# A change to a kernel

A Trainium2 kernel in Tile for eight cores. Each change is traced through the code before it is run; then its result is given, and at the end why.

## The inputs

From the reference program:

~~~python
kernel_name = 'mk_vit_tower_postln_d1_tok_img768_r4_ac5911'
~~~

The reference program's inputs, by name, type and shape, before any split over the cores:

~~~text
x: bfloat16 [32, 64, 64, 3]
L0_tok_W: bfloat16 [768, 192]
L0_tok_b: bfloat16 [192]
L0_tok_pos_emb: bfloat16 [16, 192]
L0_attn_Wq: bfloat16 [192, 192]
L0_attn_bq: bfloat16 [192]
L0_attn_Wk: bfloat16 [192, 192]
L0_attn_bk: bfloat16 [192]
L0_attn_Wv: bfloat16 [192, 192]
L0_attn_bv: bfloat16 [192]
L0_attn_Wout: bfloat16 [192, 192]
L0_attn_bout: bfloat16 [192]
L0_ffn_W1: bfloat16 [8, 192, 768]
L0_ffn_b1: bfloat16 [8, 768]
L0_ffn_W2: bfloat16 [8, 768, 192]
L0_ffn_b2: bfloat16 [8, 192]
L0_ffn_Wr: bfloat16 [192, 8]
L0_ffn_br: bfloat16 [8]
~~~

## The kernel

This version passes the check below.

~~~python
import numpy as np
import concourse.bass as bass
from concourse import mybir
from concourse.libnrt import PhysicalAddress, get_dma_mask_from_physical, logical_to_physical_core_id
BF = mybir.dt.bfloat16
F32 = mybir.dt.float32
AF = mybir.ActivationFunctionType
ALU = mybir.AluOpType
AX = mybir.AxisListType
ALLC = ("core_a", "core_b", "hbm")
GROUPS = [list(range(8))]
BANK = 2048
def input_shard_spec():
    return {
        "x": (None, ("core_a", "core_b"), "hbm", None),
        "L0_tok_pos_emb": (ALLC, None),
        "L0_ffn_W1": (ALLC, None, None),
        "L0_ffn_b1": (ALLC, None),
        "L0_ffn_W2": (ALLC, None, None),
    }
WARM = [18, 9]
def _consts():
    c = np.zeros((128, 18), np.float32)
    p = np.arange(128)
    c[:, 0] = (p // 16) % 2 == 0
    c[:, 1] = (p // 16) % 2 == 1
    c[:, 2:18] = (p[:, None] % 16) == np.arange(16)[None, :]
    return c
def _halves(src, dst):
    mask = get_dma_mask_from_physical(src, dst)
    bits = [e for e in range(16) if mask >> e & 1]
    n = len(bits) // 2
    return [sum(1 << e for e in bits[n * h : n * h + n]) for h in range(2)]
def _gather(cc, arm, outs, src):
    rank = arm.logical % 8
    chip = [
        logical_to_physical_core_id(arm.logical - rank + r, arm.node_id_4, trn_type="TRN2") for r in range(8)
    ]
    to = PhysicalAddress.from_phys(chip[0], node_id=arm.node_id_4)
    n = src.shape[0] // 2
    cc.remote_dma_fused(
        [
            bass.RemoteDMATransfer(
                dma_engine_mask=mask,
                srcs=[src[n * w : n * w + n, :]],
                dsts=[bass.Dst(outs[rank // 4][:, rank % 4, w, :], rid=to.rid, pnc=to.pnc, write_sem=cc.sems[rank // 4].sem)],
            )
            for w, mask in enumerate(_halves(chip[rank], chip[0]))
        ]
    )
    if rank == 0:
        for h in range(2):
            inc = sum(m.bit_count() for c in chip[4 * h : 4 * h + 4] for m in _halves(c, chip[0]))
            cc.wait_inc(cc.sems[h], inc, acquire=[outs[h][:]])
def _bf16(v):
    bits = np.array([v], np.float32).view(np.uint32) & np.uint32(0xFFFF0000)
    return float(bits.view(np.float32)[0])
def kernel(tc, ins, outs):
    nc = tc.nc
    ET = mybir.EngineType
    consts = nc.inline_tensor(_consts(), name="consts")
    with tc.sbuf_pool(name="sb", bufs=1) as sb, tc.psum_pool(name="ps", bufs=1) as ps:
        with tc.manual_schedule(engines={ET.PE, ET.Activation, ET.DVE, ET.Pool}):
            _emit(tc, nc, ins, outs, consts, sb, ps)
def _emit(tc, nc, ins, outs, consts, sb, ps):
    def S(name, shape, dt=BF):
        return sb.tile(shape, dt, name=name)
    def P(name, shape, bank, dt=F32):
        return ps.tile(shape, dt, name=name, offset=bank * BANK)
    cst = S("cst", [128, 18], F32)
    ident = S("ident", [128, 128])
    X = S("X", [128, 4, 2, 48])
    Wtok = S("Wtok", [99, 4, 2, 192])
    xT = S("xT", [99, 2, 4, 64])
    Wnat = [S(f"Wnat{i}", [96, 2, 193 if i == 3 else 192]) for i in range(4)]
    WT = [S(f"WT{i}", [97, 2, 192]) for i in range(4)]
    Wr = S("Wr", [128, 2, 8])
    brr = S("brr", [64, 8])
    W1a = S("W1a", [128, 768])
    W1b = S("W1b", [128, 768])
    b1p = S("b1p", [128, 768])
    ones = S("ones", [128, 512])
    W2 = S("W2", [128, 6, 192])
    b2r = S("b2r", [128, 192])
    names = ["L0_attn_Wk", "L0_attn_Wq", "L0_attn_Wv", "L0_attn_Wout"]
    bnames = ["L0_attn_bk", "L0_attn_bq", "L0_attn_bv", "L0_attn_bout"]
    def ldW(i):
        nc.sync.dma_start(out=Wnat[i][:, :, 0:192], in_=ins[names[i]].rearrange("(t p) e -> p t e", p=96))
    nc.sync.dma_start(out=X[:].rearrange("p r w c -> p (r w c)"), in_=ins["x"].rearrange("i (g r) w c -> (i g) (r w c)", g=4))
    ldW(1)
    Wtd = ins["L0_tok_W"].rearrange("(g p r) e -> p g (r e)", g=4, r=2)
    for g in (0, 2):
        nc.sync.dma_start(out=Wtok[0:96, g : g + 2].rearrange("p g r e -> p g (r e)"), in_=Wtd[:, g : g + 2])
    ldW(0)
    ldW(2)
    nc.sync.dma_start(out=cst[:], in_=consts[:, :])
    nc.sync.dma_start(out=WT[0][96:97, 1, :], in_=ins[bnames[0]][:].unsqueeze(0))
    ldW(3)
    W1d = ins["L0_ffn_W1"][0]
    nc.sync.dma_start(out=W1a[:], in_=W1d[0:128, :])
    nc.sync.dma_start(out=W1b[0:64, :], in_=W1d[128:192, :])
    nc.sync.dma_start(out=W1b[64:128, :], in_=W1d[128:192, :])
    nc.sync.dma_start(out=W2[:], in_=ins["L0_ffn_W2"][0].rearrange("(p k) d -> p k d", k=6))
    C3 = S("C3", [96, 2, 192])
    nc.vector.memset(ident[:], 0.0)
    nc.vector.memset(xT[96:99, 1, 3, :], 1.0)
    nc.gpsimd.dma_start(out=Wtok[96:98, 3, 1, :], in_=ins["L0_tok_pos_emb"][:, :])
    nc.gpsimd.dma_start(out=Wtok[98:99, 3, 1, :], in_=ins["L0_tok_b"][:].unsqueeze(0))
    nc.gpsimd.affine_select(
        out=ident[:], in_=ident[:], compare_op=ALU.not_equal, fill=1.0, base=0, pattern=[[-1, 128]], channel_multiplier=1
    )
    nc.gpsimd.tensor_copy(
        xT[96:98, 1, 3, :].rearrange("p (w i) -> p w i", w=2), ident[96:98, 96:98].unsqueeze(2).to_broadcast([2, 2, 32])
    )
    for i in (1, 2):
        nc.gpsimd.dma_start(out=WT[i][96:97, 1, :], in_=ins[bnames[i]][:].unsqueeze(0))
    hT = S("hT", [97, 2, 64])
    attnT = S("attnT", [97, 2, 64])
    hsA = S("hsA", [128, 64])
    hsB = S("hsB", [128, 64])
    everyA = [S(f"everyA{h}", [128, 8, 32]) for h in range(2)]
    everyB = S("everyB", [128, 8, 64])
    Vx = S("Vx", [128, 6, 4, 17])
    Wx = S("Wx", [128, 320])
    farS = S("farS", [128, 128])
    econst = S("econst", [64, 8], F32)
    junk = S("junk", [128, 128])
    nc.vector.memset(junk[:], 0.0)
    dps = [P(f"dp{b}", [128, 128], b) for b in (3, 1, 0, 5)]
    def warm(n, w=0, cols=128):
        for _ in range(n):
            nc.tensor.matmul(dps[w][0:cols], junk[:, 0:cols], junk[:], start=True, stop=True)
    nc.vector.memset(hT[96:97, 1, :], 1.0)
    nc.vector.memset(attnT[96:97, 1, :], 1.0)
    nc.vector.memset(Vx[:], 0.0)
    for g in range(4):
        nc.vector.memset(Vx[32 * g : 32 * g + 32, :, g, 16], 1.0)
    nc.vector.memset(ones[:], 1.0)
    A = S("A", [128, 8, 16])
    nc.vector.memset(A[64:128], 0.0)
    nc.vector.memset(C3[:], -1.0 / 64)
    nc.gpsimd.affine_select(
        out=C3[:], in_=C3[:], compare_op=ALU.not_equal, fill=191.0 / 64, base=0, pattern=[[96, 2], [-1, 192]], channel_multiplier=1
    )
    nc.vector.memset(farS[:], 1e29)
    nc.gpsimd.affine_select(
        out=farS[:], in_=farS[:], compare_op=ALU.not_equal, fill=0.0, base=0, pattern=[[-1, 128]], channel_multiplier=1
    )
    nc.gpsimd.dma_start(
        out=Wnat[3][:, :, 192:193], in_=ins[bnames[3]].rearrange("(t p o) -> p t o", t=2, o=1), allow_slow_non_contiguous=True
    )
    nc.gpsimd.dma_start(out=b2r[:], in_=ins["L0_ffn_b2"][:, :].unsqueeze(1).to_broadcast([8, 16, 192]))
    nc.gpsimd.dma_start(out=Wr[:, 0, :], in_=ins["L0_ffn_Wr"][0:128, :])
    nc.gpsimd.dma_start(out=Wr[0:64, 1, :], in_=ins["L0_ffn_Wr"][128:192, :])
    nc.gpsimd.dma_start(out=brr[:], in_=ins["L0_ffn_br"][:].unsqueeze(0).to_broadcast([64, 8]))
    outr = [S(f"outr{h}", [32, 4, 2, 192]) for h in range(2)]
    for h in range(2):
        nc.gpsimd.memset(outr[h][:], 0.0)
    maskS = cst[0:96, 0:2]
    maskD = cst[0:64, 2:18]
    nc.scalar.preload_act_table_set("exp_and_friends")
    nc.scalar.copy(b1p[:].rearrange("p (a b) -> p a b", a=6), junk[:].unsqueeze(1).to_broadcast([128, 6, 128]))
    nc.sync.dma_start(out=b1p[0:1, :], in_=ins["L0_ffn_b1"][:, :])
    warm(WARM[0])
    X2 = [S(f"X2{w}", [128, 192]) for w in range(2)]
    xps = [P(f"xps{r}", [96, 2, 128], r, BF) for r in range(2)]
    for w in range(2):
        nc.vector.tensor_copy(X2[w][:].rearrange("p (r c) -> p r c", r=4), X[:, :, w, :])
    for r in range(2):
        for w in range(2):
            for c in range(0, 96, 32):
                nc.tensor.transpose(xps[r][c : c + 32, w, :], X2[w][:, r + 2 * c : r + 2 * c + 63 : 2], ident[:])
    for g in (0, 2):
        for r in range(2):
            src = xps[r][:].rearrange("p w (i g) -> p g w i", g=4)[:, g : g + 2]
            dst = xT[0:96, r, g : g + 2].rearrange("p g (w i) -> p g w i", w=2)
            if r == 1:
                nc.scalar.copy(dst, src)
            else:
                nc.vector.tensor_copy(dst, src)
    epsc = S("epsc", [128, 2])
    nc.vector.memset(epsc[:], 0.0)
    for col, left in enumerate((np.sqrt(192 * 9e-5), np.sqrt(192 * 1e-5))):
        for row in (0, 32, 64):
            part = _bf16(left)
            nc.vector.memset(epsc[row : row + 1, col : col + 1], part)
            left -= part
    nc.vector.memset(Wx[:], 0.0)
    nc.vector.memset(econst[:], float(np.e))
    def wtrans(i, tiles, blocks=((0, 0), (0, 1), (1, 0), (1, 1))):
        for ti, to in blocks:
                for c in range(0, 96, 32):
                    nc.tensor.transpose(
                        tiles(ti, to)[c : c + 32],
                        Wnat[i][:, to, ti * 96 + c : ti * 96 + c + 32],
                        ident[0:96, 0:96],
                    )
    def kk(t):
        return 96 + t
    wq = P("wq", [96, 2, 192], 6, BF)
    wk0 = P("wk0", [96, 192], 5, BF)
    wk1 = [P(f"wk1{i}", [96, 96], (6, 0)[i], BF) for i in range(2)]
    wv = P("wv", [96, 2, 192], 3, BF)
    wo = P("wo", [97, 2, 192], 4)
    wtrans(1, lambda ti, to: wq[:, ti, to * 96 : to * 96 + 96])
    nc.scalar.copy(WT[1][0:96], wq[:])
    hps = [P("hps0", [96, 64], 2), P("hps1", [96, 64], 7)]
    order = [(g, r) for gg in (0, 2) for r in (0, 1) for g in (gg, gg + 1)]
    def emb(t, i):
        g, r = order[i]
        n = 99 if i == 7 else 96
        for c in range(0, 96, 32):
            nc.tensor.matmul(
                hps[t][c : c + 32, :],
                Wtok[0:n, g, r, t * 96 + c : t * 96 + c + 32],
                xT[0:n, r, g, :],
                start=i == 0,
                stop=i == 7,
            )
    for i in (0, 2, 4):
        for t in range(2):
            emb(t, i)
            emb(t, i + 1)
    for i in (6, 7):
        for t in range(2):
            emb(t, i)
    nc.vector.tensor_copy(hT[0:96, 0, :], hps[0][:])
    nc.scalar.copy(hT[0:96, 1, :], hps[1][:])
    wtrans(0, lambda ti, to: wk1[to] if ti else wk0[:, to * 96 : to * 96 + 96])
    nc.scalar.copy(WT[0][0:96, 0], wk0[:])
    for to in range(2):
        nc.vector.tensor_copy(WT[0][0:96, 1, to * 96 : to * 96 + 96], wk1[to][:])
    kps = [P(f"kps{t}", [96, 64], (0, 2)[t]) for t in range(2)]
    qps = [P(f"qps{t}", [96, 64], (1, 4)[t]) for t in range(2)]
    qTm = [S(f"qTm{t}", [96, 2, 64]) for t in range(2)]
    kT = [S(f"kT{t}", [96, 64]) for t in range(2)]
    def proj(i, dst):
        for to in range(2):
            for t in range(2):
                for c in range(0, 96, 32):
                    nc.tensor.matmul(
                        dst[to][c : c + 32],
                        WT[i][0 : kk(t), t, to * 96 + c : to * 96 + c + 32],
                        hT[0 : kk(t), t, :],
                        start=t == 0,
                        stop=t == 1,
                    )
    proj(1, [qps[0][:], qps[1][:]])
    for t in range(2):
        nc.vector.tensor_tensor(
            out=qTm[t][:],
            in0=qps[t][:].unsqueeze(1).to_broadcast([96, 2, 64]),
            in1=maskS.unsqueeze(2).to_broadcast([96, 2, 64]),
            op=ALU.mult,
        )
    wtrans(2, lambda ti, to: wv[:, ti, to * 96 : to * 96 + 96], ((0, 0),))
    proj(0, [kps[0][:], kps[1][:]])
    wtrans(2, lambda ti, to: wv[:, ti, to * 96 : to * 96 + 96], ((0, 1), (1, 0), (1, 1)))
    for t in range(2):
        nc.scalar.copy(kT[t][:], kps[t][:])
    nc.vector.tensor_copy(WT[2][0:96], wv[:])
    def vproj():
        for hh in range(2):
            for t in range(2):
                nc.tensor.matmul(
                    vps[hh][64 * hh : 64 * hh + 64, :],
                    hT[0 : kk(t), t, :],
                    WT[2][0 : kk(t), t, hh * 96 : hh * 96 + 96],
                    start=t == 0,
                    stop=t == 1,
                )
    vps = [P(f"vps{i}", [128, 96], (2, 0)[i]) for i in range(2)]
    rps = P("rps", [64, 193], 3)
    sps = P("sps", [128, 3, 512], 5)
    for hh in range(2):
        for w in range(2):
            g = 2 * hh + w
            for j in range(3):
                for p in range(2):
                    nc.tensor.matmul(
                        sps[32 * g : 32 * g + 32, j, 32 * p : 32 * p + 32],
                        qTm[hh][32 * j : 32 * j + 32, p, 32 * w : 32 * w + 32],
                        kT[hh][32 * j : 32 * j + 32, 32 * w : 32 * w + 32],
                        start=True,
                        stop=True,
                    )
    vproj()
    for t in range(2):
        nc.tensor.matmul(rps[:, 0:192], hT[0:96, t, :], C3[:, t, :], start=t == 0, stop=False)
    nc.tensor.matmul(rps[:, 192:193], ones[:, 0:64], epsc[:, 0:1], start=False, stop=False)
    for ti in range(2):
        for to in range(2):
            nc.tensor.matmul(
                wo[:, ti, :], Wnat[3][:, to, ti * 96 : ti * 96 + 97], C3[:, to, :], start=to == 0, stop=to == 1
            )
    sview = sps[:, :, 0:64].rearrange("p j (s k) -> p s j k", s=2)
    smax = [S(f"smax{i}", [128, 3], F32) for i in range(2)]
    sd = [S(f"sd{i}", [128, 3, 32], F32) for i in range(2)]
    E = [S(f"E{i}", [128, 96]) for i in range(2)]
    PT = [S(f"PT{i}", [128, 96]) for i in range(2)]
    avp = [P(f"avp{i}", [96, 4, 17], i) for i in range(2)]
    rec = [S(f"rec{i}", [96, 4], F32) for i in range(2)]
    an = S("an", [96, 4, 2, 16])
    def vcopy(eng, g):
        eng(Vx[32 * g : 32 * g + 32, :, g, 0:16], vps[g // 2][32 * g : 32 * g + 32, :].rearrange("p (h d) -> p h d", d=16))
    for i in range(2):
        nc.vector.tensor_reduce(out=smax[i][:], in_=sview[:, i], axis=AX.X, op=ALU.max)
    for i in range(2):
        nc.vector.tensor_tensor(
            out=sd[i][:], in0=sview[:, i], in1=smax[i][:].unsqueeze(2).to_broadcast([128, 3, 32]), op=ALU.subtract
        )
    vcopy(nc.scalar.copy, 0)
    vcopy(nc.scalar.copy, 1)
    vcopy(nc.vector.tensor_copy, 3)
    for i in range(2):
        nc.scalar.activation(E[i][:], sd[i][:].rearrange("p j k -> p (j k)"), AF.Exp, scale=0.25)
    vcopy(nc.scalar.copy, 2)
    nc.scalar.copy(WT[3][:], wo[:])
    nc.scalar.preload_act_table_set("abs_reciprocal_sqrt_and_small")
    warm(WARM[1], 1)
    for i in range(2):
        nc.vector.transpose(PT[i][:], E[i][:])
    for i in range(2):
        for j in range(3):
            nc.tensor.matmul(
                avp[i][32 * j : 32 * j + 32], PT[i][:, 32 * j : 32 * j + 32], Vx[:, 2 * j + i, :, :], start=True, stop=True
            )
    far = P("far", [128, 128], 2)
    nc.tensor.matmul(far[:], farS[:], ident[:], start=True, stop=True)
    rps2 = P("rps2", [64, 192], 7)
    for t in range(2):
        nc.tensor.matmul(rps2[:], hT[0:96, t, :], C3[:, t, :], start=t == 0, stop=False)
    fps = [P(f"fps{k}", [128, 512], (5, 6, 4, 7, 2, 3)[k]) for k in range(6)]
    b1v = b1p[:].rearrange("d (p k) -> d k p", k=6)
    def bias(k):
        nc.tensor.matmul(fps[k][:], b1v[:, k, :], ones[:], start=True, stop=False)
    bias(0)
    bias(1)
    for i in range(2):
        nc.vector.reciprocal(rec[i][:], avp[i][:, :, 16])
    for i, lo, hi in ((0, 0, 4), (1, 0, 2), (1, 2, 4)):
        nc.vector.tensor_tensor(
            out=an[:, lo:hi, i, :],
            in0=avp[i][:, lo:hi, 0:16],
            in1=rec[i][:, lo:hi].unsqueeze(2).to_broadcast([96, hi - lo, 16]),
            op=ALU.mult,
        )
    for t in range(2):
        nc.vector.transpose(attnT[0:96, t, :], an[:, 2 * t : 2 * t + 2].rearrange("p g s d -> p (g s d)"))
    for dst in (rps, rps2):
        for t in range(2):
            for c in (0, 32):
                nc.tensor.matmul(
                    dst[c : c + 32, 0:192], attnT[0 : kk(t), t, c : c + 32], WT[3][0 : kk(t), t, :], start=False, stop=t == 1
                )
    bias(2)
    def meansq(src, nm, scale=1.0):
        sq = S("sq" + nm, [64, 193])
        ss = S("ss" + nm, [64, 1], F32)
        nc.scalar.activation(sq[:], src, AF.Square, scale=scale, accum_out=ss[:])
        return ss
    rc = S("rc", [64, 192])
    dg = S("dg", [64, 64])
    ss = meansq(rps[:], "a", 192**-0.5)
    nc.scalar.activation(dg[:], far[0:64, 0:64], AF.Abs_reciprocal_sqrt, bias=ss[:])
    nc.vector.tensor_copy(rc[:], rps2[:])
    tpA = P("tpA", [128, 64], 1)
    tpB = P("tpB", [128, 64], 0)
    nc.tensor.matmul(tpA[:], rc[:, 0:128], dg[:], start=True, stop=True)
    nc.tensor.matmul(tpB[0:64, :], rc[:, 128:192], dg[:], start=True, stop=True)
    nc.tensor.matmul(tpB[64:128, :], rc[:, 128:192], dg[:], start=True, stop=True)
    nc.scalar.copy(hsA[:], tpA[:])
    nc.vector.tensor_copy(hsB[:], tpB[:])
    nc.scalar.preload_act_table_set("gelu_apprx_tanh_and_others")
    with tc.collective(
        replica_groups=GROUPS, shared_outs=[everyA[0][:], everyA[1][:], everyB[:]], sems=3, stream="x"
    ) as cc:
        for i, (e, h) in enumerate(((everyA[0], hsA[:, 0:32]), (everyA[1], hsA[:, 32:64]), (everyB, hsB[:]))):
            inc = cc.remote_dma_broadcast_einops(e[:], h, remote_sem=cc.sems[i], repeat="R p f -> S p R f")
        for i, e in enumerate((everyA[0], everyA[1], everyB)):
            cc.wait_inc(cc.sems[i], inc, acquire=[e[:]])
    w2m = S("w2m", [128, 7], F32)
    W2c = S("W2c", [128, 6, 192])
    b2c = S("b2c", [128, 192])
    nc.vector.reduce_sum(w2m[:, 0:3], W2[:, 0:3], axis=AX.X)
    bias(3)
    lps = P("lps", [64, 8], 1)
    nc.tensor.matmul(lps[:], hsA[:], Wr[:, 0, :], start=True, stop=False)
    nc.tensor.matmul(lps[:], hsB[0:64, :], Wr[0:64, 1, :], start=False, stop=True)
    bias(4)
    bias(5)
    lg = S("lg", [64, 8], F32)
    top = S("top", [64, 8], F32)
    ld = S("ld", [64, 8], F32)
    ee = S("ee", [64, 8], F32)
    esum = S("esum", [64, 1], F32)
    erec = S("erec", [64, 1], F32)
    gm = S("gm", [64, 8], F32)
    nc.vector.tensor_tensor(out=lg[:], in0=lps[:], in1=brr[:], op=ALU.add)
    nc.vector.max(top[:], lg[:])
    nc.vector.tensor_scalar(out=ld[:], in0=lg[:], scalar1=top[:, 0:1], scalar2=None, op0=ALU.subtract)
    nc.gpsimd.tensor_tensor(out=ee[:], in0=econst[:], in1=ld[:], op=ALU.pow)
    nc.vector.reduce_sum(w2m[:, 3:6], W2[:, 3:6], axis=AX.X)
    nc.vector.reduce_sum(w2m[:, 6:7], b2r[:], axis=AX.X)
    nc.vector.tensor_scalar(out=w2m[:], in0=w2m[:], scalar1=1.0 / 192, scalar2=None, op0=ALU.mult)
    for k in range(6):
        nc.vector.tensor_scalar(out=W2c[:, k, :], in0=W2[:, k, :], scalar1=w2m[:, k : k + 1], scalar2=None, op0=ALU.subtract)
    nc.vector.reduce_sum(esum[:], ee[:], axis=AX.X)
    nc.vector.reciprocal(erec[:], esum[:])
    nc.vector.scalar_tensor_tensor(out=gm[:], in0=lg[:], scalar=top[:, 1:2], in1=ee[:], op0=ALU.is_ge, op1=ALU.mult)
    nc.vector.scalar_tensor_tensor(
        out=A[0:64],
        in0=gm[:].unsqueeze(2).to_broadcast([64, 8, 16]),
        scalar=erec[:],
        in1=maskD.unsqueeze(1).to_broadcast([64, 8, 16]),
        op0=ALU.mult,
        op1=ALU.mult,
    )
    nc.vector.tensor_scalar(out=b2c[:], in0=b2r[:], scalar1=w2m[:, 6:7], scalar2=None, op0=ALU.subtract)
    Wf = S("Wf", [128, 64])
    hid = S("hid", [128, 6, 512])
    pieces = ((0, 1), (2,), (3,))
    ysb = [S(f"ysb{i}", [128, len(p), 192]) for i, p in enumerate(pieces)]
    z = [S(f"z{i}", [128, len(p), 192]) for i, p in enumerate(pieces)]
    where = {m: (i, p.index(m)) for i, p in enumerate(pieces) for m in p}
    yps = [P(f"yps{m}", [128, 192], (0, 1, 5, 6)[m]) for m in range(4)]
    W1av = W1a[:].rearrange("d (p k) -> d k p", k=6)
    W1bv = W1b[:].rearrange("d (p k) -> d k p", k=6)
    def passA(k, h):
        nc.tensor.matmul(
            fps[k][:].rearrange("p (s w i) -> p s w i", s=8, w=2)[:, :, h, :], W1av[:, k, :], everyA[h][:], start=False, stop=k >= 2 and h == 1
        )
    def passB(pr):
        for i in range(2):
            h = slice(64 * i, 64 * i + 64)
            nc.tensor.matmul(fps[2 * pr + i][:], W1bv[h, 2 * pr + i, :], everyB[h], start=False, stop=pr == 0)
    def gelu(k):
        nc.scalar.activation(
            hid[:, k, :].rearrange("p (m s a) -> p s m a", m=4, s=8),
            fps[k][:].rearrange("p (s m a) -> p s m a", s=8, m=4),
            AF.Gelu_apprx_tanh,
        )
    def ffn2(k, ms=range(4)):
        for m in ms:
            nc.tensor.matmul(yps[m][:], hid[:, k, m * 128 : m * 128 + 128], W2c[:, k, :], start=k == 0, stop=k == 5)
    for h in range(2):
        for k in range(2):
            passA(k, h)
    passB(0)
    gelu(0)
    gelu(1)
    passB(1)
    passB(2)
    for k in (2, 3, 4):
        passA(k, 0)
        passA(k, 1)
        gelu(k)
    ffn2(0)
    passA(5, 0)
    passA(5, 1)
    gelu(5)
    ffn2(1)
    ffn2(2)
    wps2 = P("wps2", [128, 64], 4)
    nc.tensor.matmul(wps2[:], A[:].rearrange("p r a -> p (r a)"), ident[:, 0:64], start=True, stop=True)
    nc.vector.tensor_copy(Wf[:], wps2[:])
    nc.vector.tensor_copy(
        Wx[:].rearrange("p (m x) -> p m x", m=4)[:, :, 0:16], wps2[:].rearrange("p (m a) -> p m a", m=4)
    )
    for m in range(4):
        for k in (3, 4, 5):
            ffn2(k, [m])
        i, o = where[m]
        if m % 2 == 0:
            nc.vector.tensor_copy(ysb[i][:, o, :], yps[m][:])
        else:
            nc.scalar.copy(ysb[i][:, o, :], yps[m][:])
    nc.scalar.preload_act_table_set("abs_reciprocal_sqrt_and_small")
    cps = P("cps", [64, 193], 7)
    nc.tensor.matmul(cps[:, 0:192], dg[:], rc[:], start=True, stop=False)
    nc.tensor.matmul(cps[:, 192:193], ones[:, 0:64], epsc[:, 1:2], start=False, stop=False)
    nc.tensor.matmul(cps[:, 0:192], Wf[:], b2c[:], start=False, stop=False)
    with tc.collective(replica_groups=GROUPS, shared_outs=[t[:] for t in z], sems=len(pieces), stream="x") as cc:
        for i in range(len(pieces)):
            inc = cc.remote_dma_broadcast_einops(
                z[i][:], ysb[i][:], remote_sem=cc.sems[i], rearrange="R (S a) m c -> S (R a) m c"
            )
        for i in range(len(pieces)):
            cc.wait_inc(cc.sems[i], inc, acquire=[z[i][:]])
    for y in ysb:
        nc.gpsimd.memset(y[0:1, 0, 0:1], 0.0)
    for m in range(4):
        i, o = where[m]
        nc.tensor.matmul(cps[:, 0:192], Wx[:, 64 * m : 64 * m + 64], z[i][:, o, :], start=False, stop=m == 3)
    rstd = S("rstd", [64, 1], F32)
    fin = S("fin", [64, 192])
    ss = meansq(cps[:], "b")
    nc.scalar.activation(rstd[:], ss[:], AF.Abs_reciprocal_sqrt, scale=1.0 / 192)
    nc.scalar.activation(fin[:], cps[:, 0:192], AF.Copy, scale=rstd[:])
    with tc.collective(replica_groups=GROUPS, shared_outs=[t[:] for t in outr], sems=2, stream="x") as cc:
        for arm in tc.SwitchCoreId([mybir.EngineType.Pool]):
            _gather(cc, arm, outr, fin)
    for h in range(2):
        nc.sync.dma_start(
            out=outs[0][:, 8 * h : 8 * h + 8, :].rearrange("i n d -> i (n d)"),
            in_=outr[h][:].rearrange("p r w f -> p (r w f)"),
        )
~~~

## The check

Each version is built for the chip and then run in the instruction-level simulator with its race detector on. The run must end, and the outputs must be finite and agree with the reference within bounds. A version can fail by a data race, a semaphore race, a deadlock, NaN or inf, wrong values, a read of memory that it has not written, or a refusal by the build. The simulator fills memory that was never written with NaN and refuses most reads of bytes that still belong to an earlier tile. Tile gives a tile its slot at its first write; tiles of one tag take their slots in the order in which the code first writes them, while other ready work may be reordered; a deadlock over slots is found when the kernel is built. The race detector takes semaphore waits and drains, with what follows from them, as order. Queue order serves between TensorE's matmuls and transposes, except in the row-tile case below; on another engine it does not order a compute instruction's write after an earlier compute instruction's read, whatever the distance. It also counts as data races, when nothing orders them, two engines on one PSUM bank and 32-partition quadrant, reads included; two matmuls from different row tiles of one tiling mode into one bank and quadrant; and two Pool instructions in which different Q7 cores both read or both write the same 16 partitions, the cores being counted from each operand's start partition. A wait on an engine's compute instruction covers its earlier compute instructions. Most reads of SBUF or PSUM bytes last written under another tensor's name are refused, padding included.

## Change 1, to the kernel above

~~~diff
--- before.py
+++ after.py
@@ -18,7 +18,7 @@
         "L0_ffn_b1": (ALLC, None),
         "L0_ffn_W2": (ALLC, None, None),
     }
-WARM = [18, 9]
+WARM = [18, 4, 4]
 def _consts():
     c = np.zeros((128, 18), np.float32)
     p = np.arange(128)
@@ -84,6 +84,10 @@
     b2r = S("b2r", [128, 192])
     names = ["L0_attn_Wk", "L0_attn_Wq", "L0_attn_Wv", "L0_attn_Wout"]
     bnames = ["L0_attn_bk", "L0_attn_bq", "L0_attn_bv", "L0_attn_bout"]
+    junk = S("junk", [128, 128])
+    nc.vector.memset(junk[:], 0.0)
+    nc.scalar.preload_act_table_set("exp_and_friends")
+    nc.scalar.copy(b1p[:].rearrange("p (a b) -> p a b", a=6), junk[:].unsqueeze(1).to_broadcast([128, 6, 128]))
     def ldW(i):
         nc.sync.dma_start(out=Wnat[i][:, :, 0:192], in_=ins[names[i]].rearrange("(t p) e -> p t e", p=96))
     nc.sync.dma_start(out=X[:].rearrange("p r w c -> p (r w c)"), in_=ins["x"].rearrange("i (g r) w c -> (i g) (r w c)", g=4))
@@ -96,6 +100,7 @@
     nc.sync.dma_start(out=cst[:], in_=consts[:, :])
     nc.sync.dma_start(out=WT[0][96:97, 1, :], in_=ins[bnames[0]][:].unsqueeze(0))
     ldW(3)
+    nc.sync.dma_start(out=b1p[0:1, :], in_=ins["L0_ffn_b1"][:, :])
     W1d = ins["L0_ffn_W1"][0]
     nc.sync.dma_start(out=W1a[:], in_=W1d[0:128, :])
     nc.sync.dma_start(out=W1b[0:64, :], in_=W1d[128:192, :])
@@ -124,8 +129,6 @@
     Wx = S("Wx", [128, 320])
     farS = S("farS", [128, 128])
     econst = S("econst", [64, 8], F32)
-    junk = S("junk", [128, 128])
-    nc.vector.memset(junk[:], 0.0)
     dps = [P(f"dp{b}", [128, 128], b) for b in (3, 1, 0, 5)]
     def warm(n, w=0, cols=128):
         for _ in range(n):
@@ -158,9 +161,6 @@
         nc.gpsimd.memset(outr[h][:], 0.0)
     maskS = cst[0:96, 0:2]
     maskD = cst[0:64, 2:18]
-    nc.scalar.preload_act_table_set("exp_and_friends")
-    nc.scalar.copy(b1p[:].rearrange("p (a b) -> p a b", a=6), junk[:].unsqueeze(1).to_broadcast([128, 6, 128]))
-    nc.sync.dma_start(out=b1p[0:1, :], in_=ins["L0_ffn_b1"][:, :])
     warm(WARM[0])
     X2 = [S(f"X2{w}", [128, 192]) for w in range(2)]
     xps = [P(f"xps{r}", [96, 2, 128], r, BF) for r in range(2)]
@@ -317,6 +317,11 @@
     vcopy(nc.scalar.copy, 2)
     nc.scalar.copy(WT[3][:], wo[:])
     nc.scalar.preload_act_table_set("abs_reciprocal_sqrt_and_small")
+    far = P("far", [128, 128], 2)
+    nc.tensor.matmul(far[:], farS[:], ident[:], start=True, stop=True)
+    rps2 = P("rps2", [64, 192], 7)
+    for t in range(2):
+        nc.tensor.matmul(rps2[:], hT[0:96, t, :], C3[:, t, :], start=t == 0, stop=False)
     warm(WARM[1], 1)
     for i in range(2):
         nc.vector.transpose(PT[i][:], E[i][:])
@@ -325,17 +330,13 @@
             nc.tensor.matmul(
                 avp[i][32 * j : 32 * j + 32], PT[i][:, 32 * j : 32 * j + 32], Vx[:, 2 * j + i, :, :], start=True, stop=True
             )
-    far = P("far", [128, 128], 2)
-    nc.tensor.matmul(far[:], farS[:], ident[:], start=True, stop=True)
-    rps2 = P("rps2", [64, 192], 7)
-    for t in range(2):
-        nc.tensor.matmul(rps2[:], hT[0:96, t, :], C3[:, t, :], start=t == 0, stop=False)
     fps = [P(f"fps{k}", [128, 512], (5, 6, 4, 7, 2, 3)[k]) for k in range(6)]
     b1v = b1p[:].rearrange("d (p k) -> d k p", k=6)
     def bias(k):
         nc.tensor.matmul(fps[k][:], b1v[:, k, :], ones[:], start=True, stop=False)
     bias(0)
     bias(1)
+    bias(2)
     for i in range(2):
         nc.vector.reciprocal(rec[i][:], avp[i][:, :, 16])
     for i, lo, hi in ((0, 0, 4), (1, 0, 2), (1, 2, 4)):
@@ -353,7 +354,9 @@
                 nc.tensor.matmul(
                     dst[c : c + 32, 0:192], attnT[0 : kk(t), t, c : c + 32], WT[3][0 : kk(t), t, :], start=False, stop=t == 1
                 )
-    bias(2)
+    dq = P("dq", [128, 128], 1)
+    for _ in range(WARM[2]):
+        nc.tensor.matmul(dq[:], junk[:], junk[:], start=True, stop=True)
     def meansq(src, nm, scale=1.0):
         sq = S("sq" + nm, [64, 193])
         ss = S("ss" + nm, [64, 1], F32)
~~~

### Trace

1. Hunks in order.
- `WARM` becomes `[18, 4, 4]`.
- `junk`, its memset, the Exp table preload and the `b1p` zeroing copy move above the sync loads.
- The `b1p[0:1, :]` DMA moves between `ldW(3)` and the W1 loads. The old copies of these lines go.
- `far` (bank 2) and `rps2` (bank 7) move before `warm(WARM[1], 1)`; the old place is deleted.
- `bias(2)` (`fps[2]`, bank 4) moves before the attention-output matmuls.
- A new PSUM tile `dq`, [128,128] fp32 in bank 1, gets four matmuls after those outputs.

2. Are names defined in time? `b1p = S("b1p", ...)` stands above `names`, and `junk` is now created just below `bnames`. `warm` still finds `junk`. `WARM[2]` exists, with value 4. All names resolve.

3. Who writes `b1p` before `b1v` reads it? The ACT copy writes all 128 partitions with zeros from `junk`, which DVE memsets first. The DMA then overwrites row 0. The two writes overlap on row 0, so Tile tracks a write-after-write dependency, and the sync queue waits on ACT, whose copy waits only on the DVE memset. Neither needs data from any load, so no cycle arises; W1 and W2 loads merely sit behind a short wait. `bias(k)` contracts 128 rows of `b1v` with ones: row 0 plus zeros, as before.

4. Does the ACT table stay right? The preload remains the first ACT instruction, followed by copies and the two Exps, then the `abs_reciprocal_sqrt_and_small` preload. Nothing new on ACT comes between, so the sequence of sets is unchanged.

5. Does the early `far` overwrite live data in bank 2? Occupants in order are `hps0`, `kps[1]`, `vps[0]`. `vps[0]` is read by `vcopy(nc.scalar.copy, 0)` and `vcopy(nc.scalar.copy, 1)`; `vcopy` 2 and 3 take `vps[1]` in bank 0. Both bank-2 reads are traced above `far`, so its first write waits for them. Those ACT copies need only `vproj` and the `Vx` memsets, all earlier. `farS` and `ident` are long written. That placement holds.

6. Bank 7 for `rps2`: `sps` at bank 5 with [128,3,512] fp32 spans banks 5, 6, 7. Its last readers are the two `sd` subtractions on DVE, traced earlier. PE waits for DVE there; DVE waits for the `sps` matmuls, already ahead in PE order. Could this PE wait block Exp, and so itself? Exp needs only `sd`, so no loop.

7. Do accumulation bits survive the longer gap? `rps2` t=0 starts and clears bank 7, quadrants 0-1; t=1 adds. Between that and the attention matmuls with `start=False`, PE writes banks 1 (`warm`), 0 and 1 (`avp`), 5, 6, 4 (`bias` 0, 1, 2). The Trainium skill's PSUM page limits a clear to the bank holding the output, so bank 7 is untouched. `rps` in bank 3 is untouched likewise.

8. `bias(2)` in bank 4: the earlier tile there is `wo`, last read by `nc.scalar.copy(WT[3][:], wo[:])`, traced above. Its group in bank 4 stays open until `passA(2, 1)`; no printed matmul starts in bank 4 until `wps2`, after `gelu(2)`. Sound.

9. `dq` in bank 1: the occupant before it is `avp[1]`, read by `reciprocal` and the two `i == 1` multiplies. The attention matmuls ahead of `dq` on PE read `attnT`, produced by DVE transposes that follow those reads; a wait on the transposes covers the earlier DVE instructions. All four `dq` writes are thus ordered after the reads, with no second engine in bank 1.

10. After `dq` comes `tpA`, also bank 1, with `start=True`, K=64. Is queue order enough, given that `rc` and `dg` do not wait on `dq`? `dq` has K=128, a single row tile spanning all rows; `tpA` uses rows 0-63. The check's exception concerns different row tiles of one tiling mode, and these are different modes, so TensorE queue order serves. MATMULs complete in program order per the skill's TensorE page, so `tpA` lands last, and its `first_mm` overwrites the zeros.

11. While `dq` runs, ACT reads `rps` (bank 3) and `far` (bank 2), and DVE reads `rps2` (bank 7). No bank is shared. `junk` is only read. The shorter warm in bank 1 still precedes `avp[1]`, whose start matmuls overwrite it.

12. Weighing: values are unchanged, each moved PSUM write follows its bank's last reader, and no wait cycle was found. The riskiest access is `dq` over `avp[1]`, closed by the `attnT` operand of the preceding matmuls; the `dq`-to-`tpA` succession is next. The forecast is a pass.

Verdict before the run: it passes the check (chance of passing: 90 in 100).

### Result

The version passed the check.

## Why change 1 passed

A near version deadlocked:

~~~text
concourse.bass_interp.DeadlockException: Deadlock detected!
Tile avp1_425 (needed by I-455, InstMatmult from kernel.py::330) is waiting for a slot of tag 'offset=2048 bytes=2048 bufs=1 align_bytes=32' of pool 'ps' (bufs=1); all of that tag's slots are held by dp1_164.
If the tiles on a line above must be live at the same time, raise bufs= for their tag or give some of them another tag.
If tiles on the same bytes must be live at the same time, give one of them other bytes, for example with offset= or a larger ring window.
Core 0, ins I-456, InstMatmult from kernel.py::330 deadlocked waiting for instruction I-455, InstMatmult from kernel.py::330 to start in instruction I-456
[cut]
~~~

From that version to this one:

~~~diff
--- before.py
+++ after.py
@@ -355,5 +355,7 @@
                     dst[c : c + 32, 0:192], attnT[0 : kk(t), t, c : c + 32], WT[3][0 : kk(t), t, :], start=False, stop=t == 1
                 )
-    warm(WARM[2], 1)
+    dq = P("dq", [128, 128], 1)
+    for _ in range(WARM[2]):
+        nc.tensor.matmul(dq[:], junk[:], junk[:], start=True, stop=True)
     def meansq(src, nm, scale=1.0):
         sq = S("sq" + nm, [64, 193])
~~~

The riskiest place is PSUM bank 1. It is written by `warm(WARM[1], 1)` through `dps[1]`, then by `avp[1]`, then by the four new filler matmuls, then by `tpA`. All of these tiles share one slot at offset 2048.

In the near version the last filler was `warm(WARM[2], 1)`, which writes `dps[1]` again. A slot is released only after a tile's last accessor, so `dp1` stayed live until those late matmuls. `avp1` needed the slot before them. TensorE is in the `manual_schedule` set, so its traced order stands: the `avp` matmuls come first and cannot step behind the late fillers. The message names exactly this: `avp1_425` waits, and all slots are "held by dp1_164".

Here `dq = P("dq", [128, 128], 1)` is a new tile. The last use of `dp1` is now the fourth matmul of `warm(WARM[1], 1)`, ahead of `avp`. `dq` takes the slot after the `reciprocal` and multiplies have read `avp[1]`, and those feed `attnT`, which the matmuls before `dq` consume. `tpA` follows `dq` on TensorE.

The deciding rule, that a tile holds its slot through its last use, comes from the message and Tile's release after all accessors. No program was built for the near version.

On a chip. No chip run of this version is shown, and a pass in the simulator leaves that open.

The trace in hindsight. The forecast was right. Step 9 came nearest: it orders `dq` after the reads of `avp[1]` and leaves no other engine in bank 1. It reasons about data hazards only. It does not ask what reuse of `dps[1]` would do to the slot, so the reason a fresh tile is needed is missing, and step 12's "no wait cycle was found" leaves unexamined how long `dp1` holds the slot of bank 1. Step 3 on the sync queue assumes traced order there, although SP is not in the `manual_schedule` set; nothing turned on that. The pass settles the moved `far`, `rps2` and `bias(2)` under the check.

To carry over. When filler matmuls are added late in a manually scheduled kernel, check whether they write an earlier tile whose bank another tile has taken in between. Such a reuse keeps the first tile live across the second, and a fresh tile avoids it.
